# A change to a kernel

A Trainium2 kernel in raw Bass. Each change is traced through the code before it is run; then its result is given, and at the end why.

## The inputs

From the reference program:

~~~python
kernel_name = 'mk_conv_preact_d2_conv_nchw64_r2_a839ab'
~~~

The reference program's inputs, by name, type and shape:

~~~text
x: float32 [32, 32, 56, 56]
L0_conv_weight: float32 [32, 3136, 288]
L0_conv_bias: float32 [32, 3136]
L1_conv_W_emb: float32 [32, 32]
L1_conv_b_emb: float32 [32]
L1_conv_W_att: float32 [64, 1]
L1_conv_b_att: float32 [1]
L1_conv_W_conv: float32 [64, 32]
L1_conv_b_conv: float32 [32]
L1_conv_gamma: float32 [32]
L1_conv_beta: float32 [32]
~~~

## The kernel

This version passes the check below. Parts that the changes do not touch are left out, as marked.

~~~python
from contextlib import ExitStack
import concourse.bass as bass
from concourse import mybir
FP32 = mybir.dt.float32
U32 = mybir.dt.uint32
BF16 = mybir.dt.bfloat16
ALU = mybir.AluOpType
ACT = mybir.ActivationFunctionType
AX = mybir.AxisListType
BATCH, C, H, W = 32, 32, 56, 56
N = H * W
K = 3
IN_DIM = C * K * K
NEIGHBOURS = 16
P = 128
# ... lines 16 to 23 left out
QN = N // PER
QH = H // PER
ROWLEN = C + 1
TCOLS = 112
TSTEP = N // TCOLS
def gate(engine, sem, value, passed):
    engine.wait_ge(sem, value)
    engine.sem_inc(passed, 1)
def normalise_input(nc, x, xg):
    x_rows = x.rearrange("b c h w -> (b c) (h w)")
    with ExitStack() as stack:
        enter = stack.enter_context
# ... lines 36 to 47 left out
        chain = enter(nc.semaphore("n0_chain"))
# ... lines 49 to 67 left out
        def _(dve):
# ... lines 69 to 71 left out
            with dve.Fori(0, GROUPS // 2) as i:
                for par in range(2):
# ... lines 74 to 80 left out
                    nc.vector.reciprocal(scale[:, par:par + 1], std[:, par:par + 1]).then_inc(chain, 1)
                    dve.wait_ge(chain, NCH + 1)
                    nc.vector.scalar_tensor_tensor(shift[:, par:par + 1], moments[:, par, 0:1], -1.0, scale[:, par:par + 1],
                                                   ALU.mult, ALU.mult).then_inc(coef_ready, 1)
                    dve.sem_clear(chain)
        @block.scalar
        def _(act):
            act.sem_inc(normed, x_free_credit)
            act.wait_ge(cleared, 3)
            with act.Fori(0, GROUPS // 2) as i:
                for par in range(2):
                    g = i * 2 + par
                    act.wait_ge(moments_ready, g + 1)
                    nc.scalar.activation(std[:, par:par + 1], moments[:, par, 1:2], ACT.Sqrt, bias=eps[:, 0:1]).then_inc(std_ready, 1)
                    act.wait_ge(coef_ready, g + 1)
                    act.wait_ge(stored[par], 16 * PER * (i + 1))
                    nc.scalar.activation(padded[:, par, :, 1:1 + W], x_in[:, par, :].rearrange("p (h w) -> p h w", w=W),
                                         ACT.Identity, bias=shift[:, par:par + 1], scale=scale[:, par:par + 1]).then_inc(normed, 1)
        @block.sync
        def _(sp):
            for par in range(2):
                sp.sem_inc(stored[par], 16 * PER)
# ... lines 103 to 115 left out
def convolve(nc, weight, xg, conv):
    SLOTS = 4
    AHEAD = 2
    CHUNKS = W // (2 * SLOTS)
    KC = K * C
    with ExitStack() as stack:
        enter = stack.enter_context
        windows = enter(nc.sbuf_tensor("windows", [KC, 2, PER, BATCH * WP], FP32))
        w_in = enter(nc.sbuf_tensor("w_in", [P, 2, SLOTS, IN_DIM], FP32))
        w_turned = enter(nc.sbuf_tensor("w_turned", [KC, 4, K * P], FP32))
        conv_sb = enter(nc.sbuf_tensor("conv_sb", [P, BATCH, QN], FP32))
        ident = enter(nc.sbuf_tensor("ident_c", [P, P], FP32))
        w_ps = enter(nc.psum_tensor("w_ps", [P, SLOTS, 512], FP32))
        conv_ps = enter(nc.psum_tensor("conv_ps", [P, 2, SLOTS, P], FP32))
# ... lines 130 to 134 left out
        turned = enter(nc.semaphore("c_turned"))
# ... lines 136 to 139 left out
        passed = enter(nc.semaphore("c_passed"))
# ... lines 141 to 154 left out
        def _(sp):
            def body(row, before, j, r, u):
# ... lines 157 to 162 left out
                sp.wait_ge(turned, before + SLOTS)
                for q in range(PER):
                    at = (row * W + j * (2 * SLOTS) + (u * SLOTS + q * QN)) * IN_DIM
                    sp.dma_start(w_in[C * q:C * (q + 1), u, :, :].rearrange("o s i -> o (s i)"),
                                 weight_rows[:, bass.ds(at, SLOTS * IN_DIM)]).then_inc(w_loaded[u], 16)
# ... lines 168 to 174 left out
        def _(pool):
            nc.gpsimd.memset(ident[:], 0.0).then_inc(ident_ready, 1)
# ... lines 177 to 180 left out
        def _(pe):
            pe.sem_inc(turned, TURN_FREE)
            pe.sem_inc(multiplied, MUL_FREE)
            pe.wait_ge(ident_ready, 2)
            def turn(before, s, u):
                pe.wait_ge(wt_ready, before + (s + 1))
                for k in range(K):
                    last = nc.tensor.transpose(w_ps[0:KC, s, k * P:(k + 1) * P], w_in[:, u, s, k::K], ident[:])
                last.then_inc(turned, 1)
            def body(row, before, j, r, u):
# ... lines 191 to 197 left out
                for s in range(SLOTS):
                    if s + AHEAD < SLOTS:
                        turn(before, s + AHEAD, u)
                    pe.wait_ge(wt_ready, before + (s + 1 + WT_FREE))
                    for k in range(K):
                        x_k = windows[:, r, :, :].rearrange("p q (b w) -> p q b w", w=WP)[:, :, :, bass.ds(j * (2 * SLOTS) + (u * SLOTS + s + k), 1)]
                        last = nc.tensor.matmul(conv_ps[:, u, s, :], w_turned[:, s, k * P:(k + 1) * P], x_k,
                                                start=k == 0, stop=k == K - 1)
                    last.then_inc(multiplied, 1)
            each_half(pe, body)
        @block.scalar
        def _(act):
            act.sem_inc(wt_ready, WT_FREE)
            def body(row, before, j, r, u):
                if u is None:
                    return
                for s in range(SLOTS):
                    act.wait_ge(turned, before + (s + 1 + TURN_FREE))
                    act.wait_ge(multiplied, before + (s - SLOTS + 1 + MUL_FREE))
                    nc.scalar.activation(w_turned[:, s, :], w_ps[0:KC, s, 0:K * P], ACT.Copy).then_inc(wt_ready, 1)
            each_half(act, body)
        @block.vector
        def _(dve):
            dve.sem_inc(copied, COPY_FREE)
            def body(row, before, j, r, u):
                if u is None:
                    return
                dve.wait_ge(multiplied, before + (SLOTS + MUL_FREE))
                for q in range(PER):
                    rows = slice(C * q, C * (q + 1))
                    last = nc.vector.tensor_copy(
                        conv_sb[rows, :, bass.ds(row * W + (j * (2 * SLOTS) + u * SLOTS), SLOTS)],
                        conv_ps[rows, u, :, C * q:C * q + BATCH].rearrange("p s b -> p b s"))
                last.then_inc(copied, 1)
            each_half(dve, body)
def prepare(nc, x, conv, bias, W_emb, W_att, feat, unit, base, half_sq, share, table):
    conv_rows, base_rows = conv.rearrange("b c n -> (b c) n"), base.rearrange("b c n -> (b c) n")
    x_rows = x.rearrange("b c h w -> (b c) (h w)")
    TBANK = 3
    TBANKS = -(-TSTEP // TBANK)
    TRING = 4
    TW = PER * ROWLEN
    STORES = 3 + 3 * PER
    with ExitStack() as stack:
        enter = stack.enter_context
# ... lines 243 to 259 left out
        table_ps = enter(nc.psum_tensor("table_ps", [P, TRING, 512], FP32))
# ... lines 261 to 264 left out
        chain = enter(nc.semaphore("p_chain"))
        chain_act = enter(nc.semaphore("p_chain_act"))
# ... lines 267 to 289 left out
        def _(sp):
            for par in range(2):
                sp.sem_inc(stored[par], 16 * STORES)
            for b in range(PER):
                sp.dma_start(bias_sb[C * b:C * (b + 1), :], bias[:, :]).then_inc(const_loaded, 16)
# ... lines 295 to 320 left out
        def _(dve):
# ... lines 322 to 330 left out
            for b in range(PER):
                nc.vector.tensor_scalar(to_table[C * b:C * (b + 1), b, C:C + 1], half_ps[C * b:C * (b + 1), 0, 1:2],
                                        1.0 - SLOPE, None, ALU.mult).then_inc(chain, 1)
                nc.vector.tensor_scalar(shares[C * b:C * (b + 1), PER + b:PER + b + 1], half_ps[C * b:C * (b + 1), 0, 0:1],
                                        SLOPE, None, ALU.mult).then_inc(chain, 1)
            dve.wait_ge(chain, 3 + 3 * PER)
            dve.sem_clear(chain)
            dve.sem_inc(const_ready, 1)
            dve.wait_ge(const_loaded, 16 * (2 * PER + 2))
            with dve.Fori(0, GROUPS // 2) as i:
                for par in range(2):
# ... lines 342 to 353 left out
                    nc.vector.reciprocal(col(par, scale), col(par, std)).then_inc(chain, 1)
                    dve.wait_ge(chain, 3 + NCH)
                    nc.vector.scalar_tensor_tensor(col(par, shift), col(par, mean), -1.0, col(par, scale),
                                                   ALU.mult, ALU.mult).then_inc(coef_ready, 1)
# ... lines 358 to 360 left out
                    nc.vector.tensor_scalar(col(par, rnorm), col(par, norm), 1e-12, 1.0 / UNIT_SCALE,
                                            ALU.max, ALU.mult).then_inc(chain, 1)
                    dve.wait_ge(chain, 4 + NCH)
                    nc.vector.reciprocal(col(par, rnorm), col(par, rnorm)).then_inc(rnorm_ready, 1)
# ... lines 365 to 371 left out
                    dve.sem_clear(chain)
        @block.scalar
        def _(act):
            act.wait_ge(const_ready, 1)
            with act.Fori(0, GROUPS // 2) as i:
                for par in range(2):
                    g = i * 2 + par
                    act.wait_ge(moments_ready, g + 1)
                    nc.scalar.activation(col(par, std), col(par, var), ACT.Sqrt, bias=eps[:, 0:1]).then_inc(std_ready, 1)
# ... lines 381 to 385 left out
                    nc.scalar.activation(squares[:, :], feat_sb[:, par, :], ACT.Square,
                                         accum_out=col(par, sumsq)).then_inc(chain_act, 1)
# ... lines 388 to 398 left out
                    for c0, n in ((0, 4), (4, 3)):
                        act.wait_ge(half_made, g * NCH + (c0 + n + 1))
                        nc.scalar.activation(half_sb[:, c0 * CH:(c0 + n) * CH].rearrange("p (a b) -> p a b", b=CH),
                                             half_ps[0:2 * PER, 0:n, 0:CH], ACT.Copy).then_inc(half_ready, 1)
                    act.sem_clear(chain_act)
        @block.tensor
        def _(pe):
            pe.wait_ge(const_loaded, 16 * (2 * PER + 2))
            nc.tensor.matmul(half_ps[:, 0, 0:2], w_emb_t[:].rearrange("k b c -> k (b c)"), w_att[:], start=True, stop=True).then_inc(shares_made, 1)
            pe.sem_inc(half_made, 1)
            pe.wait_ge(const_ready, 1)
            with pe.Fori(0, GROUPS // 2) as i:
                for par in range(2):
                    g = i * 2 + par
                    pe.wait_ge(feat_ready, g + 1)
                    for t in range(TBANKS):
# ... lines 415 to 418 left out
                        for k in range(t * TBANK, min((t + 1) * TBANK, TSTEP)):
                            at = (k - t * TBANK) * TW
                            last = nc.tensor.matmul(table_ps[0:TCOLS, t % TRING, at:at + TW],
                                                    feat_sb[:, par, k::TSTEP], to_table[:].rearrange("p b c -> p (b c)"),
                                                    start=True, stop=True)
                        last.then_inc(table_made, 1)
# ... lines 425 to 432 left out
        def _(pool):
            pool.sem_inc(half_ready, 1)
            pool.sem_inc(table_ready, 1)
# ... lines 436 to 444 left out
def split_halves(nc, half_sq, pieces):
    COLS = BATCH * N // P
    with ExitStack() as stack:
        enter = stack.enter_context
        whole = enter(nc.sbuf_tensor("whole", [P, COLS], FP32))
        left = enter(nc.sbuf_tensor("left", [P, 2, COLS], FP32))
        piece = enter(nc.sbuf_tensor("piece", [P, 3, COLS], BF16))
        loaded = enter(nc.semaphore("s_loaded"))
        chain = enter(nc.semaphore("s_chain"))
# ... lines 454 to 464 left out
        def _(dve):
            dve.wait_ge(loaded, 16)
            here = whole[:, :]
            for k in range(3):
                nc.vector.tensor_copy(piece[:, k, :], here).then_inc(cut, 1)
                if k < 2:
                    dve.wait_ge(cut, k + 1)
                    nc.vector.tensor_tensor(left[:, k, :], here, piece[:, k, :], ALU.subtract).then_inc(chain, 1)
                    dve.wait_ge(chain, k + 1)
                    here = left[:, k, :]
TILES = -(-N // P)
PAIR = 2 * TILES
ALL = BATCH * TILES
LAST = N % P
RING = 5
# ... lines 480 to 487 stand in the diff
        here = at % PAIR
        self.par, self.ring, self.half, self.c = here % 2, here % RING, here // TILES, here % TILES
        self.group = self.c // Y_TILES
        self.group_par = (self.half * Y_GROUPS + self.group) % 2
    def count(self, rate=1, extra=0):
        return self.i * (PAIR * rate) + (self.at * rate + extra)
    def same_par(self, rate, extra=0):
        return self.i * (TILES * rate) + (self.at // 2 * rate + extra)
    def batch(self, rate=1, extra=0):
        return self.i * (2 * rate) + (self.at // TILES * rate + extra)
    def pair(self, rate, extra=0):
        return self.i * rate + (self.at // PAIR * rate + extra)
    def groups(self, extra=0):
        return self.i * (2 * Y_GROUPS) + (self.at // TILES * Y_GROUPS + self.group + extra)
    def same_group_par(self, rate, extra=0):
        return self.i * (Y_GROUPS * rate) + ((self.at // TILES * Y_GROUPS + self.group) // 2 * rate + extra)
    def queries(self):
        first = min(self.c * P, N - P)
        return slice(first, first + P)
# ... lines 507 to 511 left out
    def ends_group(self):
        return self.c % Y_TILES == Y_TILES - 1 or self.c == TILES - 1
def each_step(engine, body):
    def fixed(s):
        body(lambda lag: Tile(0, s - lag) if 0 <= s - lag < ALL else None)
    for s in range(-1, STORE_LAG):
        fixed(s)
    with engine.Fori(0, BATCH // 2 - 1) as i:
        for k in range(PAIR):
            body(lambda lag: Tile(i, STORE_LAG + k - lag))
    for s in range(STORE_LAG + ALL - PAIR, ALL + STORE_LAG):
        fixed(s)
def attend(nc, feat, unit, pieces, share, table, W_emb, b_emb, W_att, b_att, W_conv, b_conv, y):
    BANK = 512
    SCH = 392
    QUAD = PER * SCH
    KD = C + 1
    PIECES = 3
    KP = C * (PER - 1) + PIECES
    H8 = NEIGHBOURS // 2
    PART = 224
    PARTS = N // PART
    EARLY = PARTS // 2
# ... lines 535 to 541 stand in the diff
    NEVER = -3.0e38
    MARGIN = 1.0e12
    TINY = 2.0 ** -22
    OWN = TILES
    STEEP = 1.0 - SLOPE
    LOADS = 2 * PER + 4
    SCORED, SUMMED = 2 * PER, PER
    with ExitStack() as stack:
        enter = stack.enter_context
        points = enter(nc.sbuf_tensor("points", [P, 2, N], FP32))
        halves = enter(nc.sbuf_tensor("halves_a", [KP, 2, N], BF16))
        minus = enter(nc.sbuf_tensor("minus", [KP, P], BF16))
        shares = enter(nc.sbuf_tensor("shares_a", [P, 2, N], FP32))
        rows = enter(nc.sbuf_tensor("rows", [P, 2, TILES + 1, ROWLEN], FP32))
        own = enter(nc.sbuf_tensor("own", [P, 2, TILES + 1], FP32))
        masked = enter(nc.sbuf_tensor("masked", [P, RING, N], FP32))
# ... lines 558 to 565 stand in the diff
        best = enter(nc.sbuf_tensor("best", [P, NEIGHBOURS], FP32))
        bound = enter(nc.sbuf_tensor("bound", [P, 2], FP32))
        bound_low = enter(nc.sbuf_tensor("bound_low", [P, 2], FP32))
        over = enter(nc.sbuf_tensor("over", [P, 2], FP32))
        under = enter(nc.sbuf_tensor("under", [P, 2], FP32))
        margin = enter(nc.sbuf_tensor("margin", [P, 2], FP32))
# ... lines 572 to 578 stand in the diff
        y_sb = enter(nc.sbuf_tensor("y_sb", [Y0 + C, 2, Y_TILES * P], FP32))
        ident = enter(nc.sbuf_tensor("ident_a", [P, P], FP32))
        emb_bias = enter(nc.sbuf_tensor("emb_bias", [C + 1, 1], FP32))
        spread = enter(nc.sbuf_tensor("spread", [C + 1, P], FP32))
        att_own = enter(nc.sbuf_tensor("att_own", [C + 1, 1], FP32))
        att_other = enter(nc.sbuf_tensor("att_other", [C + 1, 1], FP32))
        att_bias = enter(nc.sbuf_tensor("att_bias", [P, 1], FP32))
        y_own = enter(nc.sbuf_tensor("y_own", [KD, C], FP32))
        y_agg = enter(nc.sbuf_tensor("y_agg", [P, C], FP32))
        ps = enter(nc.psum_tensor("psum", [P, 8 * BANK], FP32))
# ... lines 589 to 598 left out
        own_ready = enter(nc.semaphore("a_own"))
        rises_ready = enter(nc.semaphore("a_rises"))
        logits_ready = enter(nc.semaphore("a_logits"))
        doubt_ready = enter(nc.semaphore("a_doubt"))
        doubts_made = enter(nc.semaphore("a_doubts_made"))
        doubts_in = enter(nc.semaphore("a_doubts_in"))
        masked_ready = enter(nc.semaphore("a_masked"))
        inverse_ready = enter(nc.semaphore("a_inverse"))
        inverse_made = enter(nc.semaphore("a_inverse_made"))
        inverse_in = enter(nc.semaphore("a_inverse_in"))
# ... lines 609 to 616 stand in the diff
        feat1 = enter(nc.semaphore("a_feat1"))
        y_made = enter(nc.semaphore("a_y_made"))
        y_in = enter(nc.semaphore("a_y_in"))
        y_stored0 = enter(nc.semaphore("a_y_stored0"))
        y_stored1 = enter(nc.semaphore("a_y_stored1"))
        sp_passed = enter(nc.semaphore("a_sp_passed"))
# ... lines 623 to 633 stand in the diff
                sp.sem_inc(y_stored[par], 16)
            sp.wait_ge(cleared, 6)
            with nc.allow_non_contiguous_dma(reason="a few small weights"):
                sp.dma_start(emb_bias[0:C, :], b_emb.rearrange("(k o) -> k o", o=1)).then_inc(const_loaded, 16)
                sp.dma_start(att_own[0:C, :], W_att[0:C, :]).then_inc(const_loaded, 16)
                sp.dma_start(att_own[C:C + 1, :], b_att.rearrange("(k o) -> k o", o=1)).then_inc(const_loaded, 16)
# ... lines 640 to 644 left out
            def load_batch(b, half):
# ... lines 646 to 650 left out
                with nc.allow_non_contiguous_dma(reason="a table row for each partition"):
                    sp.dma_start(rows[:, half, 0:TILES - 1, :],
                                 table[bass.ds(b * N, N - LAST), :].rearrange("(k p) c -> p k c", p=P)).then_inc(batch_in[half], 16)
                    sp.dma_start(rows[0:LAST, half, TILES - 1, :],
                                 table[bass.ds(b * N + (N - LAST), LAST), :]).then_inc(batch_in[half], 16)
                    sp.dma_start(rows[:, half, OWN, :], table[bass.ds(b * N + (N - P), P), :]).then_inc(batch_in[half], 16)
            def next_batch(t):
                gate(sp, scored, t.batch(SCORED * TILES, SCORED_FREE), sp_passed)
                gate(sp, masked_ready, t.batch(TILES, MASKED_FREE), sp_passed)
                gate(sp, summed, t.batch(SUMMED * TILES, SUMMED_FREE), sp_passed)
                load_batch(t.batch(1, 1), 1 - t.half)
            def load_features(t):
                gate(sp, y_made, t.groups(FEAT_FREE - 1), sp_passed)
                first, width = t.group_at()
                sp.dma_start(own_feat[0:C, t.group_par, 0:width],
                             feat[:, bass.ds(t.batch(N, first), width)]).then_inc(feat_in[t.group_par], 16)
            def store_y(t):
                gate(sp, y_in, t.groups(Y_FREE + 1), sp_passed)
                first, width = t.group_at()
                sp.dma_start(y[bass.ds(t.batch(), 1), :, first:first + width].rearrange("o c n -> (o c) n"),
                             y_sb[Y0:Y0 + C, t.group_par, 0:width]).then_inc(y_stored[t.group_par], 16)
            def body(tile):
                here = tile(0)
                if here and here.c == 7 and not (isinstance(here.i, int) and here.at > ALL - TILES):
                    next_batch(here)
                if tile(SUM_LAG) and tile(SUM_LAG).begins_group():
                    load_features(tile(SUM_LAG))
                if tile(STORE_LAG) and tile(STORE_LAG).ends_group():
                    store_y(tile(STORE_LAG))
# ... lines 680 to 684 left out
        def _(pool):
            pool.wait_ge(cleared, 6)
            nc.gpsimd.affine_select(out=ident[:], in_=ident[:], compare_op=ALU.not_equal, fill=1.0, base=0,
                                    pattern=[[-1, P]], channel_multiplier=1).then_inc(ident_ready, 1)
            def add_slope(t, passed):
                pool.wait_ge(rises_ready, t.count(1, 1))
                if passed is not None:
                    pool.wait_ge(masked_ready, passed.count(1, MASKED_FREE + 1))
                width = POOL_COLS // 2
                for k in range(2):
                    m = masked[:, t.ring, k * width:(k + 1) * width]
                    nc.gpsimd.tensor_tensor(m, m, shares[:, t.half, k * width:(k + 1) * width], ALU.add).then_inc(logits_ready, 1)
# ... lines 697 to 701 left out
        def _(pe):
            pe.sem_inc(scored, SCORED_FREE)
            pe.sem_inc(summed, SUMMED_FREE)
            pe.sem_inc(y_made, FEAT_FREE)
            pe.wait_ge(const_loaded, 16 * (6 + PER))
            pe.wait_ge(spread_ready, 1)
            nc.tensor.matmul(ps[:, 0:1], spread[:], att_own[:], start=True, stop=False)
            nc.tensor.matmul(ps[:, 0:1], spread[:], att_other[:], start=False, stop=True).then_inc(bias_made, 1)
            pe.wait_ge(bias_ready, 1)
            pe.wait_ge(ident_ready, 1)
            def score(t, quad):
                if quad == 0 and t.c == 0:
                    gate(pe, batch_in[t.half], t.pair(16 * LOADS, 16 * LOADS), pe_passed)
                if not (isinstance(t.i, int) and t.at == 0 and quad == 0):
                    gate(pe, scores_in, t.count(2, quad), pe_passed)
                for r in range(PER):
                    at = (quad * PER + r) * SCH
                    nc.tensor.matmul(ps[:, r * BANK:r * BANK + SCH], points[C * r:C * (r + 1), t.half, t.queries()],
                                     points[C * r:C * (r + 1), t.half, at:at + SCH], start=True, stop=False)
                for r in range(PER):
                    at = (quad * PER + r) * SCH
                    nc.tensor.matmul(ps[:, r * BANK:r * BANK + SCH], minus[C * r:C * r + PIECES, :],
                                     halves[C * r:C * r + PIECES, t.half, at:at + SCH], start=False, stop=True).then_inc(scored, 1)
            def add_doubts(t):
                gate(pe, doubt_ready, t.count(1, 1), pe_passed)
                if not (isinstance(t.i, int) and t.at == 0):
# ... lines 728 to 758 stand in the diff
                    last = nc.tensor.matmul(ps[q:q + C, SUM_BANK:SUM_BANK + P], rows[0:width, t.half, j, 0:C],
                                            turned_sb[0:width, t.par, j, :], start=j < PER, stop=j + PER >= TILES)
                    if j + PER >= TILES:
                        last.then_inc(summed, 1)
            def convolve_1x1(t):
                gate(pe, agg_ready, t.count(1, 1), pe_passed)
                gate(pe, feat_in[t.group_par], t.same_group_par(16, 16), pe_passed)
                gate(pe, y_in, t.groups(Y_FREE), pe_passed)
                width = t.group_at()[1]
                first = Y_TILES * P - width if t.c < TILES - 1 else P - width
                out = ps[Y0:Y0 + C, Y_BANK:Y_BANK + width]
# ... lines 770 to 794 stand in the diff
            act.wait_ge(bias_made, 1)
            nc.scalar.activation(att_bias[:], ps[:, 0:1], ACT.Copy, scale=STEEP).then_inc(bias_ready, 1)
            def begin_batch(t):
                act.wait_ge(bias_ready, 1)
                act.wait_ge(batch_in[t.half], t.pair(16 * LOADS, 16 * LOADS))
                nc.scalar.activation(own[:, t.half, 0:TILES - 1], rows[:, t.half, 0:TILES - 1, C], ACT.Identity,
                                     bias=att_bias[:, 0:1]).then_inc(own_ready, 1)
                nc.scalar.activation(own[:, t.half, TILES:TILES + 1], rows[:, t.half, TILES:TILES + 1, C], ACT.Identity,
                                     bias=att_bias[:, 0:1]).then_inc(own_ready, 1)
                act.wait_ge(own_ready, t.batch(2, 2))
            def rise(t, used):
                if used is not None:
                    act.wait_ge(turned, used.count(T_GROUPS, T_GROUPS))
                at = t.c if t.c < TILES - 1 else OWN
                nc.scalar.activation(masked[:, t.ring, :], shares[:, t.half, :], ACT.Relu, bias=own[:, t.half, at:at + 1],
                                     scale=STEEP / SLOPE).then_inc(rises_ready, 1)
            def copy_scores(t, quad, used):
                act.wait_ge(scored, t.count(SCORED, SCORED_FREE + PER * (quad + 1)))
                if used is not None:
                    act.wait_ge(masked_ready, used.count(1, MASKED_FREE + 1))
                nc.scalar.activation(scores[:, t.par, quad * QUAD:(quad + 1) * QUAD].rearrange("p (a b) -> p a b", b=SCH),
                                     ps[:, 0:PER * BANK].rearrange("p (a b) -> p a b", b=BANK)[:, :, 0:SCH],
                                     ACT.Copy).then_inc(scores_in, 1)
            def copy_inverse(t, used):
                act.wait_ge(inverse_made, t.count(1, 1))
                if used is not None:
                    act.wait_ge(agg_ready, used.count(1, 1))
# ... lines 822 to 860 stand in the diff
            dve.sem_inc(y_in, Y_FREE)
            dve.sem_inc(masked_ready, MASKED_FREE)
            for t, value in ((ident, 0.0), (emb_bias, 1.0), (att_own, 0.0), (att_other, 0.0)):
                nc.vector.memset(t[:], value).then_inc(cleared, 1)
            nc.vector.memset(spread[:], 1.0).then_inc(chain, 1)
            nc.vector.memset(ones[:], 1.0).then_inc(cleared, 1)
            nc.vector.memset(minus[:], -1.0).then_inc(chain, 1)
            nc.vector.memset(own_feat[C:KD, :, :], 1.0).then_inc(cleared, 1)
            nc.vector.memset(weight8[:], 1.0).then_inc(chain, 1)
            for k in range(2):
                nc.vector.memset(over[:, k:k + 1], 1.0 + (k + 1) * TINY).then_inc(chain, 1)
                nc.vector.memset(under[:, k:k + 1], 1.0 - (k + 1) * TINY).then_inc(chain, 1)
                nc.vector.memset(margin[:, k:k + 1], (k + 1) * MARGIN).then_inc(chain, 1)
            dve.wait_ge(const_loaded, 16 * (6 + PER))
            dve.wait_ge(chain, 9)
            nc.vector.memset(weight8[:, :, H8 - 1:H8], float(NEIGHBOURS)).then_inc(chain, 1)
            nc.vector.tensor_scalar(spread[:], spread[:], emb_bias[:, 0:1], None, ALU.mult).then_inc(spread_ready, 1)
            dve.wait_ge(chain, 10)
            dve.sem_clear(chain)
            steps = [0]
            def step(instruction):
                instruction.then_inc(chain, 1)
                steps[0] += 1
                return steps[0]
            def clear_chain():
                dve.wait_ge(chain, steps[0])
                dve.sem_clear(chain)
                steps[0] = 0
            def search(t, quad):
                gate(dve, scores_in, t.count(2, quad + 1), dve_passed)
# ... lines 891 to 916 stand in the diff
                return step(nc.vector.scalar_tensor_tensor(high, high, bound[:, 0:1], shares[:, t.half, POOL_COLS:N],
                                                           ALU.subtract, ALU.min))
            def mask(n, t):
                gate(dve, logits_ready, t.count(2, 2), dve_passed)
                dve.wait_ge(chain, n)
                m = masked[:, t.ring, :]
# ... lines 923 to 936 stand in the diff
                if t.begins_group():
                    gate(dve, y_made, t.groups(FEAT_FREE - 1), dve_passed)
                at = t.c % Y_TILES * P
                nc.vector.tensor_tensor(agg[:, t.group_par, at:at + P], ps[:, SUM_BANK:SUM_BANK + P], inverse_sb[:],
                                        ALU.mult).then_inc(agg_ready, 1)
            def copy_y(t):
                dve.wait_ge(y_made, t.groups(FEAT_FREE + 1))
# ... lines 944 to 986 stand in the diff
    y_rows = y.rearrange("b c n -> (b c) n")
    base_rows = base.rearrange("b c n -> (b c) n")
    out_rows = out.rearrange("b c h w -> (b c) (h w)")
    with ExitStack() as stack:
        enter = stack.enter_context
        y_all = enter(nc.sbuf_tensor("y_all", [P, GROUPS, N], FP32))
# ... lines 993 to 1002 left out
        chain = enter(nc.semaphore("o_chain"))
# ... lines 1004 to 1039 left out
        def _(dve):
            steps = [0]
            def link(instruction):
                steps[0] += 1
                instruction.then_inc(chain, 1)
                dve.wait_ge(chain, steps[0])
            link(nc.vector.memset(col(eps), EPS))
            for g in range(GROUPS):
                dve.wait_ge(y_loaded[g], 16)
                for c in range(NCH):
                    nc.vector.bn_stats(stats[:, g * NCH + c, :], y_all[:, g, c * CH:(c + 1) * CH]).then_inc(chain, 1)
                    steps[0] += 1
            dve.wait_ge(chain, steps[0])
            link(nc.vector.bn_aggr(moments[:], stats[:].rearrange("p a b -> p (a b)")))
            dve.sem_inc(cleared, 1)
# ... lines 1055 to 1059 left out
            dve.sem_inc(cleared, 1)
            dve.wait_ge(averaged, 2)
            link(nc.vector.tensor_copy(col(var), average_ps[:, 1:2]))
            dve.sem_inc(cleared, 1)
# ... lines 1064 to 1069 left out
            dve.sem_inc(coef_ready, 1)
# ... lines 1071 to 1082 left out
        def _(act):
            act.wait_ge(cleared, 3)
            nc.scalar.activation(col(std), col(var), ACT.Sqrt, bias=col(eps)).then_inc(std_ready, 1)
            act.wait_ge(coef_ready, 1)
            for g in range(GROUPS):
                nc.scalar.activation(y_all[:, g, :], y_all[:, g, :], ACT.Relu, bias=col(shift), scale=col(scale)).then_inc(relu_ready, 1)
# ... lines 1089 to 1121 left out
~~~

## The check

Each version is built for the chip and then run in the instruction-level simulator with its race detector on. The run must end, and the outputs must be finite and agree with the reference within bounds. A version can fail by a data race, a semaphore race, a deadlock, NaN or inf, wrong values, a read of memory that it has not written, or a refusal by the build. The simulator fills memory that was never written with NaN and refuses most reads of bytes that still belong to an earlier tile. The race detector takes semaphore waits and drains, with what follows from them, as order. Queue order serves between TensorE's matmuls and transposes, except in the row-tile case below; on another engine it does not order a compute instruction's write after an earlier compute instruction's read, whatever the distance. It also counts as data races, when nothing orders them, two engines on one PSUM bank and 32-partition quadrant, reads included; two matmuls from different row tiles of one tiling mode into one bank and quadrant; and two Pool instructions in which different Q7 cores both read or both write the same 16 partitions, the cores being counted from each operand's start partition. A wait on an engine's compute instruction covers its earlier compute instructions. Most reads of SBUF or PSUM bytes last written under another tensor's name are refused, padding included.

## Change 1, to the kernel above

~~~diff
--- before.py
+++ after.py
@@ -480,8 +480,10 @@
 Y_TILES = 4
 Y_GROUPS = -(-TILES // Y_TILES)
 SUM_LAG = 4
-Y_LAG = 6
-STORE_LAG = 8
+NORM_LAG = 5
+Y_LAG = 8
+COPY_LAG = 9
+STORE_LAG = 10
 class Tile:
     def __init__(self, i, at):
         self.i, self.at = i, at
@@ -535,7 +537,6 @@
     POOL_COLS = N // 2
     GROUP = 4
     T_GROUPS = -(-TILES // GROUP)
-    ACT_GROUPS = T_GROUPS - 1
     T_BANK, SUM_BANK, Y_BANK = 4 * BANK, 6 * BANK, 7 * BANK
     FLAG = Y_BANK + BANK - 1
     Y0 = 32
@@ -558,8 +559,8 @@
         scores = enter(nc.sbuf_tensor("scores", [P, 2, N], FP32))
         turned_sb = enter(nc.sbuf_tensor("turned_sb", [P, 2, TILES, P], FP32))
         top = enter(nc.sbuf_tensor("top", [P, 1], FP32))
-        minus_top = enter(nc.sbuf_tensor("minus_top", [P, 2], FP32))
-        total = enter(nc.sbuf_tensor("total", [P, 2], FP32))
+        minus_top = enter(nc.sbuf_tensor("minus_top", [P, RING], FP32))
+        total = enter(nc.sbuf_tensor("total", [P, RING], FP32))
         found = enter(nc.sbuf_tensor("found", [P, 2, PARTS, H8], FP32))
         rest = enter(nc.sbuf_tensor("rest", [P, PARTS * H8], FP32))
         weight8 = enter(nc.sbuf_tensor("weight8", [P, PARTS, H8], FP32))
@@ -572,7 +573,7 @@
         above = enter(nc.sbuf_tensor("above", [P, 1], FP32))
         doubts = enter(nc.sbuf_tensor("doubts", [1, 1], U32))
         ones = enter(nc.sbuf_tensor("ones", [P, 1], FP32))
-        inverse = enter(nc.sbuf_tensor("inverse", [P, 2], FP32))
+        inverse = enter(nc.sbuf_tensor("inverse", [P, RING], FP32))
         inverse_sb = enter(nc.sbuf_tensor("inverse_sb", [P, P], FP32))
         agg = enter(nc.sbuf_tensor("agg", [P, 2, Y_TILES * P], FP32))
         own_feat = enter(nc.sbuf_tensor("own_feat", [KD, 2, Y_TILES * P], FP32))
@@ -609,8 +610,7 @@
         top_ready = enter(nc.semaphore("a_top"))
         exp_ready = enter(nc.semaphore("a_exp"))
         turned = enter(nc.semaphore("a_turned"))
-        turned_act = enter(nc.semaphore("a_turned_act"))
-        turned_dve = enter(nc.semaphore("a_turned_dve"))
+        turned_in = enter(nc.semaphore("a_turned_in"))
         summed = enter(nc.semaphore("a_summed"))
         agg_ready = enter(nc.semaphore("a_agg"))
         feat0 = enter(nc.semaphore("a_feat0"))
@@ -623,11 +623,12 @@
         pe_passed = enter(nc.semaphore("a_pe_passed"))
         dve_passed = enter(nc.semaphore("a_dve_passed"))
         chain = enter(nc.semaphore("a_chain"))
+        exact = enter(nc.semaphore("a_exact"))
         block = enter(nc.Block())
         batch_in, feat_in, y_stored = [batch0, batch1], [feat0, feat1], [y_stored0, y_stored1]
         SCORED_FREE, SUMMED_FREE, MASKED_FREE, Y_FREE, FEAT_FREE = 1, 1, 1, 1, 2
-        def score_columns(n):
-            return slice(n * SCH, (n + 1) * SCH)
+        def turned_bank(t, g):
+            return T_BANK + (t.par * T_GROUPS + g) % 2 * BANK
         @block.sync
         def _(sp):
             for par in range(2):
@@ -728,31 +729,25 @@
                     gate(pe, doubts_in, t.count(), pe_passed)
                 nc.tensor.matmul(ps[0:1, FLAG:FLAG + 1], above[:], ones[:], start=True, stop=True).then_inc(doubts_made, 1)
             def turn(t, g):
-                begun = not (isinstance(t.i, int) and t.at == 0)
                 if g == 0:
                     gate(pe, exp_ready, t.count(1, 1), pe_passed)
-                    if begun:
-                        gate(pe, turned_dve, t.count(), pe_passed)
-                elif g == 1:
-                    if begun:
-                        gate(pe, turned_act, t.count(ACT_GROUPS), pe_passed)
-                else:
-                    gate(pe, turned_act, t.count(ACT_GROUPS, g - 1), pe_passed)
-                bank = T_BANK + g % 2 * BANK
+                if g >= 2 or not (isinstance(t.i, int) and t.at == 0):
+                    gate(pe, turned_in, t.count(T_GROUPS, g - 1), pe_passed)
+                bank = turned_bank(t, g)
                 for u in range(min(GROUP, TILES - g * GROUP)):
                     j = g * GROUP + u
                     width = min(P, N - j * P)
                     last = nc.tensor.transpose(ps[0:width, bank + u * P:bank + (u + 1) * P],
                                                masked[:, t.ring, j * P:j * P + width], ident[:])
                 last.then_inc(turned, 1)
-            def aggregate(t):
+            def spread_inverse(t):
                 if not (isinstance(t.i, int) and t.at == 0):
                     gate(pe, agg_ready, t.count(), pe_passed)
                 gate(pe, inverse_ready, t.count(1, 1), pe_passed)
-                nc.tensor.matmul(ps[:, SUM_BANK + P:SUM_BANK + 2 * P], inverse[:, t.par:t.par + 1].to_broadcast([P, P]), ident[:],
+                nc.tensor.matmul(ps[:, SUM_BANK + P:SUM_BANK + 2 * P], inverse[:, t.ring:t.ring + 1].to_broadcast([P, P]), ident[:],
                                  start=True, stop=True).then_inc(inverse_made, 1)
-                gate(pe, turned_act, t.count(ACT_GROUPS, ACT_GROUPS), pe_passed)
-                gate(pe, turned_dve, t.count(1, 1), pe_passed)
+            def aggregate(t):
+                gate(pe, turned_in, t.count(T_GROUPS, T_GROUPS), pe_passed)
                 gate(pe, inverse_in, t.count(1, 1), pe_passed)
                 for j in range(TILES):
                     width, q = min(P, N - j * P), C * (j % PER)
@@ -770,25 +765,31 @@
                 nc.tensor.matmul(out, y_agg[:], agg[:, t.group_par, first:first + width], start=True, stop=False)
                 nc.tensor.matmul(out, y_own[:], own_feat[:, t.group_par, 0:width], start=False, stop=True).then_inc(y_made, 1)
             def body(tile):
-                past, coming = tile(3), tile(-1)
-                if tile(1):
-                    add_doubts(tile(1))
+                here, coming, past, older = tile(0), tile(-1), tile(3), tile(SUM_LAG)
+                if older:
+                    turn(older, 5)
                 if coming:
                     score(coming, 0)
+                if older:
+                    turn(older, 6)
                 if past:
                     turn(past, 0)
+                if here:
+                    add_doubts(here)
+                if past:
                     turn(past, 1)
-                if tile(SUM_LAG):
-                    aggregate(tile(SUM_LAG))
+                if coming:
+                    score(coming, 1)
+                if past:
+                    turn(past, 2)
+                    turn(past, 3)
                 if tile(Y_LAG) and tile(Y_LAG).ends_group():
                     convolve_1x1(tile(Y_LAG))
                 if past:
-                    for g in range(2, T_GROUPS - 1):
-                        turn(past, g)
-                if coming:
-                    score(coming, 1)
-                if past:
-                    turn(past, T_GROUPS - 1)
+                    turn(past, 4)
+                if older:
+                    spread_inverse(older)
+                    aggregate(older)
             each_step(pe, body)
         @block.scalar
         def _(act):
@@ -822,39 +823,42 @@
                 nc.scalar.activation(inverse_sb[:], ps[:, SUM_BANK + P:SUM_BANK + 2 * P], ACT.Copy).then_inc(inverse_in, 1)
             def exponentiate(t):
                 act.wait_ge(top_ready, t.count(1, 1))
-                nc.scalar.activation(masked[:, t.ring, :], masked[:, t.ring, :], ACT.Exp, bias=minus_top[:, t.par:t.par + 1],
-                                     accum_out=total[:, t.par:t.par + 1]).then_inc(exp_ready, 1)
-            def copy_turned(t, g, used):
+                nc.scalar.activation(masked[:, t.ring, :], masked[:, t.ring, :], ACT.Exp, bias=minus_top[:, t.ring:t.ring + 1],
+                                     accum_out=total[:, t.ring:t.ring + 1]).then_inc(exp_ready, 1)
+            def copy_turned(t, g, used=None):
                 act.wait_ge(turned, t.count(T_GROUPS, g + 1))
-                if g == 0 and used is not None:
+                if used is not None:
                     act.wait_ge(summed, used.count(SUMMED, SUMMED_FREE + SUMMED))
-                bank = T_BANK + g % 2 * BANK
-                nc.scalar.activation(turned_sb[:, t.par, g * GROUP:(g + 1) * GROUP, :].rearrange("p a b -> p (a b)"),
-                                     ps[:, bank:bank + BANK], ACT.Copy).then_inc(turned_act, 1)
+                bank, width = turned_bank(t, g), min(BANK, TILES * P - g * BANK)
+                high = P if g < T_GROUPS - 1 else LAST
+                nc.scalar.activation(turned_sb[0:high, t.par, g * GROUP:g * GROUP + width // P, :].rearrange("p a b -> p (a b)"),
+                                     ps[0:high, bank:bank + width], ACT.Copy).then_inc(turned_in, 1)
             def body(tile):
-                here, past, coming = tile(0), tile(3), tile(-1)
-                if past:
-                    copy_turned(past, 0, tile(5))
-                    copy_turned(past, 1, None)
-                if tile(SUM_LAG):
-                    copy_inverse(tile(SUM_LAG), tile(SUM_LAG + 1))
-                if tile(2):
-                    exponentiate(tile(2))
-                if past:
-                    copy_turned(past, 2, None)
-                if here:
-                    if here.c == 0:
-                        begin_batch(here)
-                    rise(here, tile(RING))
-                if past:
-                    copy_turned(past, 3, None)
+                coming, past, older = tile(-1), tile(3), tile(SUM_LAG)
+                if older:
+                    copy_turned(older, 6)
                 if coming:
                     copy_scores(coming, 0, tile(1))
                 if past:
-                    copy_turned(past, 4, None)
-                    copy_turned(past, 5, None)
+                    copy_turned(past, 0, tile(5))
+                    copy_turned(past, 1)
+                if coming:
+                    if coming.c == 0:
+                        begin_batch(coming)
+                    rise(coming, tile(RING - 1))
+                if past:
+                    copy_turned(past, 2)
                 if coming:
                     copy_scores(coming, 1, None)
+                if past:
+                    copy_turned(past, 3)
+                if older:
+                    copy_inverse(older, tile(SUM_LAG + 1))
+                if tile(1):
+                    exponentiate(tile(1))
+                if past:
+                    copy_turned(past, 4)
+                    copy_turned(past, 5)
             each_step(act, body)
         @block.vector
         def _(dve):
@@ -891,26 +895,26 @@
                 for c in range(quad * EARLY, (quad + 1) * EARLY):
                     n = step(nc.vector.max(found[:, t.par, c, :], scores[:, t.par, c * PART:(c + 1) * PART]))
                 return n
-            def settle_doubts(t):
+            def ask_doubts(t):
                 dve.wait_ge(doubts_made, t.count(1, 1))
                 nc.vector.tensor_scalar(doubts[:], ps[0:1, FLAG:FLAG + 1], float(P * NEIGHBOURS), None, ALU.subtract).then_inc(doubts_in, 1)
+            def settle_doubts(t):
                 gate(dve, doubts_in, t.count(1, 1), dve_passed)
                 in_doubt = dve.value_load(doubts[0:1, 0:1], min_val=0, max_val=1 << 20)
-                s, n = scores[:, t.par, :], steps[0]
-                dve.wait_ge(chain, n)
+                s = scores[:, t.par, :]
                 with dve.If(in_doubt > 0):
-                    nc.vector.match_replace(s, best[:, 0:H8], s, NEVER).then_inc(chain, 1)
-                    dve.wait_ge(chain, n + 1)
-                    nc.vector.max(best[:, H8:NEIGHBOURS], s).then_inc(chain, 1)
-                    dve.wait_ge(chain, n + 2)
-                    nc.vector.match_replace(s, best[:, H8:NEIGHBOURS], s, NEVER).then_inc(chain, 1)
-                    dve.wait_ge(chain, n + 3)
-                    nc.vector.tensor_scalar(s, s, -1.0, None, ALU.mult).then_inc(chain, 1)
-                    nc.vector.memset(bound[:], 1.0e38).then_inc(chain, 1)
+                    nc.vector.match_replace(s, best[:, 0:H8], s, NEVER).then_inc(exact, 1)
+                    dve.wait_ge(exact, 1)
+                    nc.vector.max(best[:, H8:NEIGHBOURS], s).then_inc(exact, 1)
+                    dve.wait_ge(exact, 2)
+                    nc.vector.match_replace(s, best[:, H8:NEIGHBOURS], s, NEVER).then_inc(exact, 1)
+                    dve.wait_ge(exact, 3)
+                    nc.vector.tensor_scalar(s, s, -1.0, None, ALU.mult).then_inc(exact, 1)
+                    nc.vector.memset(bound[:], 1.0e38).then_inc(exact, 1)
                 with dve.Else():
-                    dve.sem_inc(chain, 5)
-                steps[0] += 5
-                dve.wait_ge(chain, steps[0])
+                    dve.sem_inc(exact, 5)
+                dve.wait_ge(exact, 5)
+                dve.sem_clear(exact)
             def bar(t):
                 low, high = scores[:, t.par, 0:POOL_COLS], scores[:, t.par, POOL_COLS:N]
                 step(nc.vector.tensor_scalar(low, low, bound[:, 0:1], 0.0, ALU.subtract, ALU.min))
@@ -923,14 +927,10 @@
                 nc.vector.tensor_tensor_reduce(m, m, scores[:, t.par, :], 1.0, NEVER, ALU.add, ALU.max, top[:, 0:1]).then_inc(masked_ready, 1)
             def negate_top(t):
                 dve.wait_ge(masked_ready, t.count(1, MASKED_FREE + 1))
-                nc.vector.tensor_scalar(minus_top[:, t.par:t.par + 1], top[:], -1.0, None, ALU.mult).then_inc(top_ready, 1)
-            def copy_turned(t):
-                dve.wait_ge(turned, t.count(T_GROUPS, T_GROUPS))
-                bank = T_BANK + ACT_GROUPS % 2 * BANK
-                nc.vector.tensor_copy(turned_sb[0:LAST, t.par, TILES - 1, :], ps[0:LAST, bank:bank + P]).then_inc(turned_dve, 1)
+                nc.vector.tensor_scalar(minus_top[:, t.ring:t.ring + 1], top[:], -1.0, None, ALU.mult).then_inc(top_ready, 1)
             def invert_total(t):
                 dve.wait_ge(exp_ready, t.count(1, 1))
-                nc.vector.reciprocal(inverse[:, t.par:t.par + 1], total[:, t.par:t.par + 1]).then_inc(inverse_ready, 1)
+                nc.vector.reciprocal(inverse[:, t.ring:t.ring + 1], total[:, t.ring:t.ring + 1]).then_inc(inverse_ready, 1)
             def normalise(t):
                 dve.wait_ge(summed, t.count(SUMMED, SUMMED_FREE + SUMMED))
                 gate(dve, inverse_in, t.count(1, 1), dve_passed)
@@ -944,43 +944,41 @@
                 dve.wait_ge(y_stored[t.group_par], t.same_group_par(16, 16))
                 width = t.group_at()[1]
                 nc.vector.tensor_copy(y_sb[Y0:Y0 + C, t.group_par, 0:width], ps[Y0:Y0 + C, Y_BANK:Y_BANK + width]).then_inc(y_in, 1)
+            def merge(t, n):
+                found_all = found[:, t.par, :, :].rearrange("p a b -> p (a b)")
+                last = best[:, NEIGHBOURS - 1:NEIGHBOURS]
+                dve.wait_ge(chain, n)
+                n = step(nc.vector.max(best[:, 0:H8], found_all))
+                dve.wait_ge(chain, n)
+                n = step(nc.vector.match_replace(rest[:], best[:, 0:H8], found_all, NEVER))
+                dve.wait_ge(chain, n)
+                n = step(nc.vector.max(best[:, H8:NEIGHBOURS], rest[:]))
+                dve.wait_ge(chain, n)
+                n = step(nc.vector.scalar_tensor_tensor(bound_low[:], over[:], last, margin[:], ALU.mult, ALU.subtract))
+                dve.wait_ge(chain, n)
+                n = step(nc.vector.scalar_tensor_tensor(bound[:], under[:], last, bound_low[:], ALU.mult, ALU.min))
+                dve.wait_ge(chain, n)
+                nc.vector.scalar_tensor_tensor(rest[:], found_all, bound[:, 1:2], weight8[:].rearrange("p a b -> p (a b)"),
+                                               ALU.is_ge, ALU.mult, accum_out=above[:, 0:1]).then_inc(doubt_ready, 1)
             def body(tile):
-                here, before, past = tile(0), tile(1), tile(3)
+                here, coming = tile(0), tile(-1)
                 if here:
-                    search(here, 0)
-                if past:
-                    invert_total(past)
-                if tile(Y_LAG + 1) and tile(Y_LAG + 1).ends_group():
-                    copy_y(tile(Y_LAG + 1))
-                if before:
-                    settle_doubts(before)
-                    mask(bar(before), before)
+                    merge(here, search(here, 1))
+                if tile(NORM_LAG):
+                    normalise(tile(NORM_LAG))
+                if tile(1):
+                    negate_top(tile(1))
+                if tile(COPY_LAG) and tile(COPY_LAG).ends_group():
+                    copy_y(tile(COPY_LAG))
+                if tile(3):
+                    invert_total(tile(3))
                 if here:
-                    n = search(here, 1)
-                    found_all = found[:, here.par, :, :].rearrange("p a b -> p (a b)")
-                if before:
-                    negate_top(before)
+                    ask_doubts(here)
+                if coming:
+                    search(coming, 0)
                 if here:
-                    dve.wait_ge(chain, n)
-                    n = step(nc.vector.max(best[:, 0:H8], found_all))
-                if tile(SUM_LAG):
-                    normalise(tile(SUM_LAG))
-                if here:
-                    dve.wait_ge(chain, n)
-                    n = step(nc.vector.match_replace(rest[:], best[:, 0:H8], found_all, NEVER))
-                if past:
-                    copy_turned(past)
-                if here:
-                    last = best[:, NEIGHBOURS - 1:NEIGHBOURS]
-                    dve.wait_ge(chain, n)
-                    n = step(nc.vector.max(best[:, H8:NEIGHBOURS], rest[:]))
-                    dve.wait_ge(chain, n)
-                    n = step(nc.vector.scalar_tensor_tensor(bound_low[:], over[:], last, margin[:], ALU.mult, ALU.subtract))
-                    dve.wait_ge(chain, n)
-                    n = step(nc.vector.scalar_tensor_tensor(bound[:], under[:], last, bound_low[:], ALU.mult, ALU.min))
-                    dve.wait_ge(chain, n)
-                    nc.vector.scalar_tensor_tensor(rest[:], found_all, bound[:, 1:2], weight8[:].rearrange("p a b -> p (a b)"),
-                                                   ALU.is_ge, ALU.mult, accum_out=above[:, 0:1]).then_inc(doubt_ready, 1)
+                    settle_doubts(here)
+                    mask(bar(here), here)
                 clear_chain()
             each_step(dve, body)
 def normalise_output(nc, y, base, gamma, beta, out):
~~~

### Trace

1. The diff, in order.
- Lags: `Y_LAG` 6→8, `STORE_LAG` 8→10, new `NORM_LAG`=5 and `COPY_LAG`=9. `ACT_GROUPS` is removed.
- `minus_top`, `total` and `inverse` go from 2 columns to `RING`=5.
- `turned_act`/`turned_dve` become `turned_in`. `exact` and `turned_bank` are added.
- PE: `turn` is re-gated, `aggregate` is split into `spread_inverse` and `aggregate`, and the body is reordered.
- ACT: `copy_turned` handles all 7 groups. `rise`, `begin_batch` and `exponentiate` move one step earlier.
- DVE: `settle_doubts` is split, the exact path counts on `exact`, `merge` is a function, `normalise` moves to lag 5, `copy_y` to lag 9 and `mask` to lag 0.

2. Constants. N=3136 gives TILES=25, PAIR=50, ALL=800, LAST=64, T_GROUPS=7, Y_GROUPS=7. `each_step` runs fixed steps -1..9, then the loop at 10+k, then fixed steps 760..809. The largest lag is 10, so no loop tile has a negative `at`. PAIR is a multiple of 2 and of 5, so parity and ring stay continuous.

3. Turned banks. With global index G=7n+g, the bank is G%2 because `par` follows n. Does PE overwrite an uncopied bank? `gate(pe, turned_in, t.count(T_GROUPS, g - 1))` waits for G-1 copies, so index G-2 is out. Tile 0 with g=0 or 1 skips the gate, since both banks are fresh. For g=6 the copy width is min(512, 3200-3072)=128 and `high`=64, exactly what the transpose with width 64 wrote. For g=5 the width is 512. No unwritten PSUM is read.

4. `turned_sb` reuse. `copy_turned(past, 0, tile(5))` waits for `summed` of tile s-5, which has the same parity. PE issues that aggregate at the end of step s-1, so the buffer is free and the wait can be met.

5. `masked` ring. `rise(coming, tile(RING - 1))` writes the slot of tile s-4 after `turned` reaches `used.count(7, 7)`. PE issues `turn(older, 6)` in step s, before anything that needs this `rise`. The order holds.

6. Scores and doubts. `copy_scores(coming, 0, tile(1))` waits for the mask of s-1, issued in DVE step s-1. `merge(here, ...)` raises `doubt_ready` before `ask_doubts(here)` waits on `doubts_made`. PE reaches `add_doubts(here)` after `turn(past, 0)`, whose exponential came in ACT step s-2. `best` and `bound` are covered by the chain waits in `merge`, and the PE round trip covers its last read of `bound`. On either branch `exact` reaches 5, is waited for and is cleared on DVE alone. `top` is rewritten by `mask` after `negate_top`; the gate on `doubts_in`, issued later by DVE, covers that earlier read.

7. SUM_BANK. `spread_inverse` waits `gate(pe, agg_ready, t.count())`, so the previous tile must be normalised. `aggregate` waits for `inverse_in`, so ACT has left the bank. This protects the data. It also makes PE in step s wait for DVE's normalise of tile s-5, which DVE issues in the same step s. Can that normalise always finish?

8. Its waits are `summed` (PE step s-1), `inverse_in` (ACT step s-1), and at a group start `gate(dve, y_made, t.groups(FEAT_FREE - 1), dve_passed)`. `y_made` starts at 2 and rises once per `convolve_1x1`, so group G asks for G+1, that is, groups 0..G-2 convolved. PE convolves at step end+8.

9. First trips. Group 2 begins at tile 8, normalised in DVE step 13, and needs 3: group 0 ends at tile 3 and is convolved in step 11. Group 3 (tile 12, step 17) needs group 1, convolved in step 15. Group 6 (tile 24, step 29) needs 7: group 4 ends at tile 19, convolved in step 27. All are met while the groups have four tiles.

10. Batch edge. `ends_group` is `self.c % Y_TILES == Y_TILES - 1 or self.c == TILES - 1`, so group 5 ends at tile 23 and group 6 is tile 24 alone. Tile 25 has half=1, c=0, group 0: `groups(1)` = 1*7+0+1 = 8. The body of `begins_group` is left out; its name and the two-slot `agg` reuse place c=0 as a group start.
- PE convolutions: tiles 3, 7, 11, 15, 19 in steps 11, 15, 19, 23, 27, so `y_made`=7. Tile 23 comes in step 31 and tile 24 in step 32.
- DVE step 30: `normalise(tile(5))` is tile 25 and waits for `y_made` >= 8, which needs PE step 31.

11. Can PE reach step 31? In step 30 it passes `turn(26, 5)`, `score(31, 0)`, `turn(26, 6)` and `turn(27, 0)`. It passes `add_doubts(30)` because DVE ran `merge` before `normalise`, then the remaining turns up to 4, for which ACT supplies copies 0..2 of tile 27. The convolution slot holds tile 22, with c%4=2, so nothing is convolved. Then comes `spread_inverse(tile 26)`: `gate(pe, agg_ready, 26)`. Only `normalise` raises `agg_ready`; tiles 0..24 give 25, and the 26th is tile 25's, held in step 10.

12. Could an unseen credit on `agg_ready` break this? `normalise` raises it once per tile, and the exemption `if not (isinstance(t.i, int) and t.at == 0)` together with `agg_ready, t.count(1, 1)` in `convolve_1x1` show counting from zero. So PE in step 30 waits for DVE's `agg_ready`=26, and DVE in step 30 waits for PE's `y_made`=8. Neither queue passes its wait, and ACT stops at `copy_inverse(26)`.

13. Was this cycle closed before? `normalise` ran at lag 4 and `convolve_1x1` at lag 6. Tile 25's normalise in step 29 needed tile 23's convolution, issued in PE step 29 after `aggregate(25)`, which needed only tile 24 normalised. The new lags put that convolution behind a gate on its own waiter.

14. Remaining places. SP's `load_features` for group 7 (step 29) also waits for step 31, but PE needs those features only later, so it forms no earlier cycle. `copy_y` at lag 9 follows its convolution by one step. The ring-indexed `total`, `minus_top` and `inverse` are written before they are read.

15. Weighing. No race or unwritten read turned up before step 30. The PE/DVE cycle at the first batch boundary rests on fixed counts and is met on every schedule, so the forecast is a deadlock.

Verdict before the run: it deadlocks (chance of passing: 4 in 100).

### Result

The version deadlocked.

~~~text
DeadlockException: Deadlock detected!
simulate(): machine quiescent with 7 timeline(s) still parked — deadlock:
  Core 0: PE waits for DVE, DVE waits for PE.
  The program has branches, so an instruction said to be still to come may never run.
  Core 0: PE is stuck at I-6250 (EventSemaphore, just before kernel.py:747): a_agg (Sem174) is 25 and must be >= 26. DVE I-18873 (TensorTensor, kernel.py:940) adds 1 on each pass of its loop, and DVE is stuck in that loop at I-20569; 94 more instructions would add to it.
  Core 0: DVE is stuck at I-20569 (EventSemaphore, just before kernel.py:940): a_y_made (Sem177) is 7 and must be >= 8. PE I-3910 (Matmult, kernel.py:766) adds 1 on each pass of its loop, and PE is stuck in that loop at I-6250; 27 more instructions would add to it.
  Core 0: SP is stuck at I-2071 (EventSemaphore, just before kernel.py:666): a_y_made (Sem177) is 7 and must be >= 8. PE I-3910 (Matmult, kernel.py:766) adds 1 on each pass of its loop, and PE is stuck in that loop at I-6250; 27 more instructions would add to it.
  Core 0: PL is stuck at I-2587 (TensorTensor, kernel.py:697): a_masked (Sem165) is 31 and must be >= 32. DVE I-26695 (ISA, kernel.py:927) adds 1 on each pass of its loop, and DVE is stuck in that loop at I-20569; 89 more instructions would add to it.
  Core 0: ACT is stuck at I-15497 (EventSemaphore, just before kernel.py:823): a_inverse_made (Sem167) is 26 and must be >= 27. PE I-3783 (Matmult, kernel.py:747) adds 1 on each pass of its loop, and PE is stuck in that loop at I-6250; 93 more instructions would add to it.
~~~

## Trying a fix

Steps 10 and 11 hold: `a_agg` stands at 25 of 26 for PE, `a_y_made` at 7 of 8 for DVE. Tile 23's convolution must precede `spread_inverse` in PE step 30, so `Y_LAG` must be 7; `COPY_LAG` follows to 8, because tile 24's convolution needs group 5's copy.

~~~diff
--- before.py
+++ after.py
@@ -482,6 +482,6 @@
 SUM_LAG = 4
 NORM_LAG = 5
-Y_LAG = 8
-COPY_LAG = 9
+Y_LAG = 7
+COPY_LAG = 8
 STORE_LAG = 10
 class Tile:
~~~

PE step 30 now convolves tile 23 before its gate on `agg_ready` 26, so DVE can normalise tile 25. In step 31 the convolution of tile 24 needs `y_in` 7; DVE copies group 5 in that step, after only `summed` from PE step 30. `STORE_LAG` stays 10: the store of group 4 in SP step 29 precedes the copy of group 6 in step 32. Later batch edges repeat this spacing. A hidden race in the exact path or another reordered buffer remains the risk. Chance of passing: 86 in 100.

The patched version passed the check.

The run confirms that both shortened lags pass together; neither was tried alone, and the patched version was not run on a chip. The patch cures the fault without added waits and gives up one step of the change's distance for `convolve_1x1` and `copy_y`. "`Y_LAG` must be 7" is too strict: by the counts 7 is the largest lag that works with `NORM_LAG` 5 and this order of PE's body. The forecast's "after only `summed`" is false: `scores_in`, `inverse_in`, `y_made` and `y_stored` are awaited too.

## Why change 1 failed

Each queue runs in order, so a wait cannot end if its releasing instruction stands behind another wait that itself needs, directly or through other queues, work that comes after the first wait. The rule comes from the code. Before the change, `Y_LAG = 6` kept tile 23's convolution in PE step 29, ahead of PE's gate on `agg_ready` 26 in step 30. A chip would hang too (not run); the Trainium skill's page "Debugging Trainium Hangs" lists unsatisfiable semaphore waits as a cause.

The trace in hindsight. Steps 10 to 12 decided it, and the message bears out their values. Step 12 placed ACT at `copy_inverse` of tile 26, where `a_inverse_made` is 26 and 27 is wanted, and step 14's SP wait for group 7 is in the message as well. Step 10 took tile 25 as a group start, since the body of `begins_group` is left out; DVE's stop at that gate confirms it. Step 12 inferred that `agg_ready` has no starting credit; the printed 25 settles that. The patched version passed with only the two lags shortened, which agrees with this account.

To carry over. When a software pipeline's lags change, recount each gate whose wait or releasing instruction moved, by its lag or by its place in the body, and do so also where the spacing is irregular, such as where a group is shorter than the rest (here one tile at the batch end). Check that the other engine can reach the release without the work held by that gate.
